# A change to a kernel

A Trainium2 kernel in raw Bass. Each change is traced through the code before it is run; then its result is given, and at the end why.

## The inputs

From the reference program:

~~~python
kernel_name = 'mk_metaformer_d2_conv_nchw128_r4_d44d09'
~~~

The reference program's inputs, by name, type and shape:

~~~text
x: float32 [8, 32, 24, 24]
L0_conv_W_trans: float32 [96, 32]
L0_ffn_gate_w: float32 [16, 32]
L0_ffn_gate_b: float32 [16]
L0_ffn_weight1: float32 [16, 33, 128]
L0_ffn_weight2: float32 [16, 129, 32]
L1_conv_Wconv: float32 [32, 32]
L1_conv_bconv: float32 [32]
L1_conv_Wa: float32 [81, 81]
L1_conv_ba: float32 [81]
L1_conv_Wb: float32 [81, 81]
L1_conv_bb: float32 [81]
L1_conv_Wc: float32 [81, 81]
L1_conv_bc: float32 [81]
L1_ffn_ffn_w1: float32 [33, 19, 32, 128]
L1_ffn_ffn_b1: float32 [33, 19, 128]
L1_ffn_ffn_w2: float32 [33, 19, 128, 32]
L1_ffn_ffn_b2: float32 [33, 19, 32]
L1_ffn_wq: float32 [33, 19, 32, 32]
L1_ffn_wk: float32 [33, 19, 32, 32]
L1_ffn_wv: float32 [33, 19, 32, 32]
L1_ffn_wo: float32 [33, 19, 32, 32]
L1_ffn_attn_mask: bool [33, 19]
L1_ffn_ffn_mask: bool [33, 19]
~~~

## The kernel

This version passes the check below. Parts that the changes do not touch are left out, as marked.

~~~python
from contextlib import ExitStack
import concourse.bass as bass
import numpy as np
from concourse import mybir
B, C, HH, WW = 8, 32, 24, 24
S = HH * WW
P = 128
TB = P // C
T = B // TB
HS = S // 2
HEADS, HD, NBR = 4, C // 4, 9
PW = WW + 2
QS = S // 4
TRI = 3
E_, H1, K_ = 16, 128, 8
SC_, NCH = 96, S // 96
FULL, TAIL = S // P, S % P
R, NP = 9, 3
R2, NPT = R * R, NP * NP
RV = HH // NP
V2 = RV * RV
BAND = NP * V2
GRP = P // NPT
NGRP = -(-B * C // GRP)
GW = GRP * NPT
NB_, NOPS = 33, 19
MWORDS = -(-NB_ * NOPS // 4)
NONE = 4 * 1000
INV = 1.0 / R
_COLS = [("idn", P), ("cen", P), ("mean", T * 32), ("heads", T * P), ("hsum", T * 32), ("own", TB), ("blk", GW),
         ("ebias", P), ("obias", P), ("iop", NOPS), ("istep", NB_)]
OFF, _o = {}, 0
for _n, _w in _COLS:
    OFF[_n] = (_o, _o + _w)
    _o += _w
NCST = _o
def constant_table():
    t = np.zeros((P, NCST), np.float32)
    p = np.arange(P)
    def put(name, a):
        t[:a.shape[0], OFF[name][0]:OFF[name][0] + a.shape[1]] = a
# ... lines 42 to 61 left out
    put("ebias", (e[:, None] == p[None, :] // B).astype(np.float32))
    put("obias", (e[:, None] == p[None, :] % E_).astype(np.float32))
    put("iop", np.arange(NOPS, dtype=np.float32)[None, :])
    put("istep", 4 * NOPS * np.arange(NB_, dtype=np.float32)[None, :])
    return t
def row_table():
    return 4 * np.arange(NB_ * NOPS, dtype=np.float32)[None, :]
def metaformer(nc, x, L0_conv_W_trans, L0_ffn_gate_w, L0_ffn_gate_b, L0_ffn_weight1, L0_ffn_weight2,
               L1_conv_Wconv, L1_conv_bconv, L1_conv_Wa, L1_conv_ba, L1_conv_Wb, L1_conv_bb, L1_conv_Wc,
# ... lines 71 to 73 left out
    ALU, ACT, AX = mybir.AluOpType, mybir.ActivationFunctionType, mybir.AxisListType
    ctx = ExitStack()
    with ctx:
        def sb(name, shape, dt=f32):
            return ctx.enter_context(nc.sbuf_tensor(name, shape, dt))
        def sem(name):
            return ctx.enter_context(nc.semaphore(name))
        cst = sb("cst", [P, NCST])
        def con(name, rows=P, first=0):
            return cst[first:first + rows, OFF[name][0]:OFF[name][1]]
        idn = con("idn")
        prods = sb("prods", [P, T, NBR + 1, S])
        x_in = prods[:, :, NBR, :]
        xs = [None] + [sb(f"x{i}", [P, T, S]) for i in (1, 2, 3)]
        sq = sb("sq", [P, T, S])
        xc = sb("xc", [P, T, S])
        std = sb("std", [P, QS])
        rstd = sb("rstd", [P, QS])
        spread = sb("spread", [P, T, 4, P])
        y = sb("y", [P, T, S])
        q_sb = sb("q_sb", [P, T, S])
        kpad = sb("kpad", [P, T, HH + 2, PW])
        vpad = sb("vpad", [P, T, HH + 2, PW])
        w_nat = sb("w_nat", [96, C])
        gw_nat = sb("gw_nat", [E_, C])
        wc_nat = sb("wc_nat", [C, C])
        qkv_bd = sb("qkv_bd", [P, 3, P])
        gate_bd = sb("gate_bd", [P, TB * E_])
        conv_bd = sb("conv_bd", [P, P])
        att = sb("att", [P, NBR, QS])
        attn = sb("attn", [P, NBR, QS])
        rtile = sb("rtile", [P, 4, QS])
        smax2 = sb("smax2", [P, 2, QS])
        smax = sb("smax", [P, QS])
        ssum = sb("ssum", [P, QS])
        srec = sb("srec", [P, QS])
        gb = sb("gb", [P, 1])
        logit = sb("logit", [P, S])
# ... lines 112 to 154 left out
        both = sb("both", [1, NB_ * NOPS])
# ... lines 156 to 167 left out
        h0 = prods[0:C, 1, 0:B, :]
        hb = xc[0:C, 0, 0:S]
        qT_ = xc[0:C, 1, 0:S]
        kT_ = prods[0:C, 0, 0, :]
        vk = q_sb[0:SC_, 0, 0:NCH * C].rearrange("k (c d) -> k c d", c=NCH)
        qi = sb("qi", [C, SC_])
        nmax = sb("nmax", [SC_, 2])
        prow = prods[0:SC_, 0, 1, :]
        arow = prods[0:SC_, 0, 2, :]
        rsum = sb("rsum", [SC_, 1])
        rrec = sb("rrec", [SC_, 1])
        aT = q_sb[0:SC_, 1, :].rearrange("k (c q) -> k c q", c=NCH)
        oT = prods[0:C, 0, 3, :]
        aw = sb("aw", [C, 4, C])
        PS = ctx.enter_context(nc.psum_tensor("PS", [P, 8, 512], f32))
        x_ld = [sem(f"x_ld{i}") for i in range(3)]
        c0_in, c1_in, c2_in, gb_ld, w_ld, wconv_ld, ew_ld, mask_ld, out_st = (
            sem(n) for n in ("c0_in", "c1_in", "c2_in", "gb_ld", "w_ld", "wconv_ld", "ew_ld", "mask_ld", "out_st"))
        border0, sq_set, eps_set, bd_zero, xT_ones, code_st = (
            sem(n) for n in ("border0", "sq_set", "eps_set", "bd_zero", "xT_ones", "code_st"))
        wT_done, wT_copied, mab_done, mab_copied, spread_zero, spread_rdy = (
            sem(n) for n in ("wT_done", "wT_copied", "mab_done", "mab_copied", "spread_zero", "spread_rdy"))
        xc_rdy, xc_copied, sq_rdy, var_rdy, std_rdy, rstd_rdy, rwide_rdy, y_rdy = (
            sem(n) for n in ("xc_rdy", "xc_copied", "sq_rdy", "var_rdy", "std_rdy", "rstd_rdy", "rwide_rdy", "y_rdy"))
        qkv_done, qkv_rdy, prod_rdy, gprod_rdy, score_rdy, smax_rdy, sdiff_rdy, sexp_rdy, ssum_rdy = (
            sem(n) for n in ("qkv_done", "qkv_rdy", "prod_rdy", "gprod_rdy", "score_rdy", "smax_rdy", "sdiff_rdy", "sexp_rdy",
                             "ssum_rdy"))
        wide_rdy, wide_used, pair_rdy, trio_rdy, scaled_rdy, attn_rdy, tail_rdy = (
            sem(n) for n in ("wide_rdy", "wide_used", "pair_rdy", "trio_rdy", "scaled_rdy", "attn_rdy", "tail_rdy"))
        total_rdy, x1_half, acc_rdy, x1_rdy, x2_rdy, x3_rdy = (
            sem(n) for n in ("total_rdy", "x1_half", "acc_rdy", "x1_rdy", "x2_rdy", "x3_rdy"))
        logit_done, logit_rdy, yT_done, yT_rdy, top_rdy, ntop_rdy, rest_rdy, mine_rdy, prob_rdy, prec_rdy = (
            sem(n) for n in ("logit_done", "logit_rdy", "yT_done", "yT_rdy", "top_rdy", "ntop_rdy", "rest_rdy",
                             "mine_rdy", "prob_rdy", "prec_rdy"))
        pick_rdy, pickT_done, pickT_rdy, pool_done, pool_dve, pool_act, hid_done, hid_rdy, hidT_done, hidT_rdy = (
            sem(n) for n in ("pick_rdy", "pickT_done", "pickT_rdy", "pool_done", "pool_dve", "pool_act", "hid_done",
                             "hid_rdy", "hidT_done", "hidT_rdy"))
        eo_done, eo_rdy, eoT_done, eobd_rdy, scat_done = (
            sem(n) for n in ("eo_done", "eo_rdy", "eoT_done", "eobd_rdy", "scat_done"))
        pT_done, xT_rdy, u_done, u_rdy, gram_done, gram_rdy, cval_rdy, yv_done, yv_rdy, back_done = (
            sem(n) for n in ("pT_done", "xT_rdy", "u_done", "u_rdy", "gram_done", "gram_rdy", "cval_rdy", "yv_done",
                             "yv_rdy", "back_done"))
        late_rdy, next_rdy, h_upd, row_done, ctl_step, ctrl_rdy, fw_ld, aw_ld = (
            sem(n) for n in ("late_rdy", "next_rdy", "h_upd", "row_done", "ctl_step", "ctrl_rdy", "fw_ld", "aw_ld"))
        fw1_ld = [sem(f"fw1_ld{j}") for j in range(TB)]
        fb1_ld, x3b_rdy, fw_free, f1_done, relu_rdy, z_done, fin_rdy = (
            sem(n) for n in ("fb1_ld", "x3b_rdy", "fw_free", "f1_done", "relu_rdy", "z_done", "fin_rdy"))
        waited = sem("waited")
        at_pe, at_dve, at_act = (sem(n) for n in ("at_pe", "at_dve", "at_act"))
        def half(t, first=0):
            return PS[:, first + 2 * t:first + 2 * t + 2, 0:HS]
        XB, VB = (0, 4, 0, 0), (4, 0, 4, 4)
        def cut(a, t):
            return a[:, t, 0:S].rearrange("p (g s) -> p g s", g=2)
        def patches(a, i):
            return a.rearrange("p (r i c j) -> p i j r c", r=RV, i=NP, c=RV)[:, i, :, :, :]
        def band(first, i):
            return PS[:, first + i // 2, (i % 2) * BAND:(i % 2 + 1) * BAND].rearrange("p (j r c) -> p j r c", j=NP, r=RV)
        def rows24(a):
            return a.rearrange("p g (r c) -> p g r c", c=WW)
        def inner(a, t):
            return a[:, t, 1:1 + HH, 1:1 + WW].rearrange("p (g r) c -> p g r c", g=2)
        QKV = [(0, 0, 0), (1, 0, 4), (0, 1, 2), (1, 1, 6), (2, 0, 0), (2, 1, 2)]
        WIDE_BANK = (4, 0)
        NDVE = 6
        WIDE = T * NBR // TRI
        last_w = (B * C - (NGRP - 1) * GRP) * NPT
        QUADS = [(g, min(4, NGRP - g)) for g in range(0, NGRP, 4)]
        GRAM_BANK = [0, 1, 2, 3, 4]
        CVAL_BANK = [5, 6, 7, 0, 1]
        YV_BANK = [5, 6, 7, 2, 3]
        BACK_BANK = [0, 4]
        HID_BANK = (0, 2, 6)
        PAIRS = -(-NPT // 2)
        APE_I, ADVE_I, AACT_I = 3, 7, 1
        APE_B, ADVE_B, AACT_B = 2 + NCH * APE_I, 3 + NCH * ADVE_I, NCH * AACT_I
        FW_DMAS = 16 * 2
        ADVE_R = 1 + B * ADVE_B
        def pool_src(j, e):
            a = PS[j * C:(j + 1) * C, 3, 0:2 * TB * E_].rearrange("c (t b g e) -> c b e g t", t=T, b=TB, e=TB)
            return a[:, j, e, :, :]
        def pool_dst(j, e):
            a = pool_bd[e * C:(e + 1) * C, :, :].rearrange("c g (e t b) -> c e b g t", e=TB, t=T)
            return a[:, e, j, :, :]
        x_sem = (None, x1_rdy, x2_rdy, x3_rdy)
        y_sem = (y_rdy, y_rdy, y_rdy, h_upd)
        def patch_pair(a, i):
            n = min(2, NPT - 2 * i)
            return a.rearrange("k (b p) -> k p b", p=NPT)[:, 2 * i:2 * i + n, :]
        def gw_of(g):
            return GW if g < NGRP - 1 else last_w
        def wait_for(eng, signal, value):
            eng.wait_ge(signal, value)
            if not isinstance(value, int):
                eng.sem_inc(waited, 1)
        def band_add(vec, t, i):
            px = slice(i * BAND, (i + 1) * BAND)
            return vec.tensor_tensor(patches(y[:, t, :], i), xs[3][:, t, px].rearrange("p (j r c) -> p j r c", j=NP, r=RV),
                                     h[:, t, px].rearrange("p (j r c) -> p j r c", j=NP, r=RV), ALU.add)
        def final_add(vec, t):
            for i in range(NP):
                last = band_add(vec, t, i)
            last.then_inc(fin_rdy, 1)
        block = ctx.enter_context(nc.Block())
        @block.sync
        def _(sp):
            for g in range(2):
                sp.dma_start(cut(x_in, 0)[:, g, :], x[0:TB].rearrange("b c h w -> (b c) (h w)")[:, g * HS:(g + 1) * HS]).then_inc(x_ld[g], 16)
            sp.dma_start(w_nat[:, :], L0_conv_W_trans).then_inc(w_ld, 16)
            sp.dma_start(gw_nat[:, :], L0_ffn_gate_w).then_inc(w_ld, 16)
            sp.dma_start(wc_nat[:, :], L1_conv_Wconv).then_inc(w_ld, 16)
            sp.dma_start(cst[:, OFF["mean"][0]:OFF["hsum"][0]], consts[:, OFF["mean"][0]:OFF["hsum"][0]]).then_inc(c1_in, 16)
            sp.dma_start(cst[:, OFF["hsum"][0]:], consts[:, OFF["hsum"][0]:]).then_inc(c2_in, 16)
            sp.dma_start(gb[:, :], L0_ffn_gate_b.rearrange("(o e) -> o e", o=1).to_broadcast([B, E_]).unsqueeze(2)).then_inc(gb_ld, 16)
            sp.dma_start(mask32[0:1, 0, :], L1_ffn_attn_mask).then_inc(mask_ld, 16)
            sp.dma_start(mask32[0:1, 1, :], L1_ffn_ffn_mask).then_inc(mask_ld, 16)
            sp.dma_start(rowc[:, :], row_codes).then_inc(mask_ld, 16)
            for i, (w, b) in enumerate(((L1_conv_Wa, L1_conv_ba), (L1_conv_Wb, L1_conv_bb), (L1_conv_Wc, L1_conv_bc))):
                dst = (wa, wb, wc)[i]
                sp.dma_start(dst[:, 0:V2].rearrange("o (r c) -> o r c", r=RV),
                             w.rearrange("o (r c) -> o r c", r=R)[:, 0:RV, 0:RV]).then_inc(wconv_ld, 16)
                sp.dma_start(dst[:, V2:V2 + 1], b.rearrange("(p o) -> p o", o=1)).then_inc(wconv_ld, 16)
            for j in range(TB):
                sp.dma_start(bc_rows[:, j * C:(j + 1) * C], L1_conv_bconv.partition_broadcast(V2)).then_inc(wconv_ld, 16)
            for e in range(TB):
                sp.dma_start(ew1[e * C:(e + 1) * C, :, :],
                             L0_ffn_weight1[e::TB, 0:C, :].rearrange("g c h -> c g h")).then_inc(ew_ld, 16)
            sp.dma_start(eb1[:, :], L0_ffn_weight1[:, C, :]).then_inc(ew_ld, 16)
            sp.dma_start(ew2[:, :, :], L0_ffn_weight2[:, 0:H1, :].rearrange("e h c -> h e c")).then_inc(ew_ld, 16)
            sp.dma_start(eb2[:, :], L0_ffn_weight2[:, H1, :]).then_inc(ew_ld, 16)
            steps, cr, row_no = (sp.alloc_register(n) for n in ("sp_steps", "sp_code", "sp_row"))
            sp.reg_mov(steps, 0)
            sp.wait_ge(border0, 1)
            sp.wait_ge(ctrl_rdy, 1)
            sp.reg_load(cr, ctrl[0:1, 0:1])
            with sp.While(lambda: sp.snap(cr) < NONE):
                c_ = sp.snap(cr, min_val=0, max_val=4 * NB_ * NOPS - 1)
                sp.reg_mov(row_no, c_ >> 2)
                rw = sp.snap(row_no, min_val=0, max_val=NB_ * NOPS - 1)
                def of_step(w):
                    if len(w.shape) == 4:
                        return w.rearrange("b o c d -> (b o) c d")[bass.ds(rw, 1), :, :].rearrange("o c d -> (o c) d")
                    return w.rearrange("b o c -> (b o) c")[bass.ds(rw, 1), :].rearrange("o c -> c o")
                with sp.If((c_ & 2) > 0):
                    for i, w in enumerate((L1_ffn_wq, L1_ffn_wk, L1_ffn_wv, L1_ffn_wo)):
                        sp.dma_start(aw[:, i, :], of_step(w)).then_inc(aw_ld, 16)
                with sp.If((c_ & 1) > 0):
                    wait_for(sp, fw_free, sp.snap(steps, min_val=0, max_val=NB_) + 1)
                    for j in range(TB):
                        sp.dma_start(fw1[j * C:(j + 1) * C, j, :], of_step(L1_ffn_ffn_w1)).then_inc(fw1_ld[j], 16)
                        if j == 0:
                            sp.dma_start(fb1[:, :], of_step(L1_ffn_ffn_b1)).then_inc(fb1_ld, 16)
                    sp.dma_start(fw2[:, :], of_step(L1_ffn_ffn_w2)).then_inc(fw_ld, 16)
                    sp.dma_start(fb2[:, :], of_step(L1_ffn_ffn_b2).unsqueeze(0).to_broadcast([TB, C, 1])).then_inc(fw_ld, 16)
                sp.reg_add(steps, steps, 1)
                wait_for(sp, ctrl_rdy, sp.snap(steps) + 1)
                sp.reg_load(cr, ctrl[0:1, 0:1])
            done = T * sp.snap(steps, min_val=0, max_val=NB_)
            for t in range(T):
                wait_for(sp, fin_rdy, done + t + 1)
                sp.dma_start(out[t * TB:(t + 1) * TB].rearrange("b c h w -> (b c) (h w)"), y[:, t, :]).then_inc(out_st, 16)
            sp.wait_ge(out_st, 16 * T)
        @block.gpsimd
        def _(pool):
            nc.gpsimd.memset(sq[:, 0, 0:HS], 0.0).then_inc(sq_set, 1)
            nc.gpsimd.memset(eps6[:, :], 1e-6)
            nc.gpsimd.memset(tab[:, :], 0.0)
            nc.gpsimd.memset(eps5[:, :], 1e-5).then_inc(eps_set, 1)
            nc.gpsimd.memset(qkv_bd[:, :, :], 0.0)
            nc.gpsimd.memset(gate_bd[:, :], 0.0)
            nc.gpsimd.memset(conv_bd[:, :], 0.0).then_inc(bd_zero, 1)
            nc.gpsimd.memset(kpad[:, :, :, :], 0.0)
            nc.gpsimd.memset(pool_bd[:, :, :], 0.0)
# ... lines 341 to 350 left out
            for t in range(T):
                pool.wait_ge(qkv_rdy, 2 * t + 2)
                for n in range(NDVE, NBR):
                    dy, dx = divmod(n, 3)
                    nc.gpsimd.tensor_tensor(prods[:, t, n, :].rearrange("p (r c) -> p r c", c=WW),
                                            q_sb[:, t, :].rearrange("p (r c) -> p r c", c=WW),
                                            kpad[:, t, dy:dy + HH, dx:dx + WW], ALU.mult).then_inc(gprod_rdy, 1)
            pool.wait_ge(ssum_rdy, 2)
            nc.gpsimd.tensor_tensor(attn[:, :, :], att[:, :, :], srec[:, :].unsqueeze(1).to_broadcast([P, NBR, QS]),
                                    ALU.mult).then_inc(attn_rdy, 1)
            def trio(u):
                t, m3 = divmod(u, NBR // TRI)
                a, c = prods[:, t, m3 * TRI, :], prods[:, t, m3 * TRI + 2, :]
                pool.wait_ge(pair_rdy, u + 1)
                nc.gpsimd.tensor_tensor(a, a, c, ALU.add).then_inc(trio_rdy, 1)
                pool.wait_ge(trio_rdy, u + 1)
                return a
# ... lines 368 to 389 left out
            pool.wait_ge(code_st, 6)
            nc.gpsimd.tensor_tensor(bits, bits, anyf[:, :], ALU.mult).then_inc(code_st, 1)
            pool.wait_ge(code_st, 7)
            nc.gpsimd.tensor_scalar(bits, bits, float(NONE), None, ALU.add).then_inc(code_st, 1)
# ... lines 394 to 398 left out
        def _(pe):
            def keep_clock(n, bank):
                for i in range(n):
                    nc.tensor.matmul(PS[:, bank, 0:HS], sq[:, 0, 0:P], sq[:, 0, 0:HS], start=True, stop=True)
            def centre(i, src, t):
                for g in range(2):
                    pe.wait_ge(*((x_ld[(g, 2)[t]], 16) if i == 0 else (x_sem[i], t + 1)))
                    nc.tensor.matmul(PS[:, XB[i] + 2 * t + g, 0:HS], con("cen"), cut(src, t)[:, g, :],
                                     start=True, stop=True).then_inc(xc_rdy, 1)
            def variances(i):
                mean = con("mean").rearrange("p (t m) -> p t m", t=T)
                for t in range(T):
                    for q in range(4):
                        if q % 2 == 0:
                            pe.wait_ge(sq_rdy, 2 * (T * i + t) + q // 2 + 1)
                        last = nc.tensor.matmul(PS[32 * q:32 * q + 32, VB[i], 0:QS], mean[:, t, :], sq[:, t, q * QS:(q + 1) * QS],
                                                start=(t == 0), stop=(t == T - 1), skip_group_check=True)
                last.then_inc(var_rdy, 1)
                keep_clock(2, VB[i] + 1)
            def widen(i):
                pe.wait_ge(rstd_rdy, i + 1)
                if i == 0:
                    pe.wait_ge(spread_rdy, 1)
                for t in range(T):
                    for q in range(4):
                        if i == 0 and t == 1 and q == 2:
                            pe.wait_ge(wT_copied, 2)
                        last = nc.tensor.matmul(PS[:, VB[i] + 2 * t + q // 2, (q % 2) * QS:(q % 2 + 1) * QS], spread[:, t, q, :],
                                                rstd[:, :], start=True, stop=True)
                    last.then_inc(rwide_rdy, 1)
            def layernorm(i, src):
                for t in range(T):
                    centre(i, src, t)
                variances(i)
                widen(i)
            pe.wait_ge(sq_set, 1)
            keep_clock(3, 7)
            pe.wait_ge(c0_in, 16)
            centre(0, x_in, 0)
            centre(0, x_in, 1)
            pe.wait_ge(w_ld, 16 * 3)
            nc.tensor.transpose(PS[0:C, 7, 0:96], w_nat[:, :], idn[0:96, 0:96])
            nc.tensor.transpose(PS[0:C, 7, 96:96 + E_], gw_nat[:, :], idn[0:E_, 0:E_])
            nc.tensor.transpose(PS[0:C, 7, 112:112 + C], wc_nat[:, :], idn[0:C, 0:C]).then_inc(wT_done, 1)
            pe.wait_ge(c1_in, 16)
            variances(0)
            widen(0)
            def qkv_product(i):
                w, t, bank = QKV[i]
                pe.wait_ge(y_rdy, t + 1)
                for g in range(2):
                    last = nc.tensor.matmul(PS[:, bank + g, 0:HS], qkv_bd[:, w, :], cut(y, t)[:, g, :], start=True, stop=True)
                last.then_inc(qkv_done, 1)
            for i in range(4):
                qkv_product(i)
            pe.wait_ge(c2_in, 16)
            pe.wait_ge(qkv_rdy, 2)
            hsum = con("hsum").rearrange("p (t m) -> p t m", t=T)
            for t in range(T):
                if t == 1:
                    pe.wait_ge(wconv_ld, 16 * 10)
                    nc.tensor.matmul(PS[0:V2 + 1, 7, 0:V2 + 1], wa[:, :], wb[:, :], start=True, stop=True)
                    nc.tensor.transpose(PS[0:V2 + 1, 7, P:P + R2], wc[:, :], idn[0:R2, 0:R2]).then_inc(mab_done, 1)
                for n in range(NBR):
                    if t == 0 and n == 2 * TRI:
                        pe.wait_ge(qkv_rdy, 4)
                    if n < NDVE:
                        pe.wait_ge(prod_rdy, NDVE * t + n + 1)
                    else:
                        pe.wait_ge(gprod_rdy, (NBR - NDVE) * t + n - NDVE + 1)
                    for q in range(4):
                        last = nc.tensor.matmul(PS[32 * q:32 * q + 32, 4 + n // TRI, (n % TRI) * QS:(n % TRI + 1) * QS],
                                                hsum[:, t, :], prods[:, t, n, q * QS:(q + 1) * QS],
                                                start=(t == 0 and n % TRI == 0), stop=(t == T - 1), skip_group_check=True)
                    if t == T - 1 and n % TRI == TRI - 1:
                        last.then_inc(score_rdy, 1)
            qkv_product(4)
            qkv_product(5)
            pe.wait_ge(mab_copied, 1)
            for u in range(WIDE):
                t, m = divmod(u, NBR // TRI)
                base = WIDE_BANK[u % 2]
                if t == 0:
                    pe.wait_ge(sexp_rdy, m + 1)
                else:
                    pe.wait_ge(attn_rdy, 1)
                if u == 1:
                    pe.wait_ge(qkv_rdy, 6)
                if u >= 2:
                    pe.wait_ge(wide_used, u - 1)
                for q in (3, 0, 1, 2):
                    if u == 0 and q < NBR // TRI:
                        pe.wait_ge(sdiff_rdy, q + 1)
                    last = nc.tensor.matmul(PS[:, base + q, 0:TRI * QS], spread[:, t, q, :],
                                            (att, attn)[t][:, m * TRI:(m + 1) * TRI, :], start=True, stop=True)
                if u in (1, 2):
                    pe.wait_ge(ssum_rdy, 2)
                    for q in range(4):
                        last = nc.tensor.matmul(PS[:, base + q, TRI * QS:TRI * QS + QS // 2], spread[:, 0, q, :],
                                                srec[:, (u - 1) * QS // 2:u * QS // 2], start=True, stop=True, skip_group_check=True)
                last.then_inc(wide_rdy, 1)
            pe.wait_ge(wide_used, WIDE - 1)
            def centre_part(t, src, first=False, last=False):
                for g in range(2):
                    done = nc.tensor.matmul(PS[:, XB[1] + 2 * t + g, 0:HS], con("cen"), src[:, g * HS:(g + 1) * HS],
                                            start=first, stop=last, skip_group_check=True)
                    if last:
                        done.then_inc(xc_rdy, 1)
            centre_part(0, x_in[:, 0, :], first=True)
            pe.wait_ge(scaled_rdy, 1)
            centre_part(0, prods[:, 0, 0, :], last=True)
            pe.wait_ge(acc_rdy, 3)
            centre_part(1, prods[:, 1, 1, :], first=True)
            pe.wait_ge(tail_rdy, TRI)
            centre_part(1, prods[:, 1, NBR - 1, :])
            pe.wait_ge(total_rdy, 2)
            centre_part(1, prods[:, 1, 4, :], last=True)
            variances(1)
            widen(1)
            for t in range(T):
                pe.wait_ge(y_rdy, T + t + 1)
                for g in range(2):
                    last = nc.tensor.matmul(PS[64 * t:64 * t + 64, 4 + g, 0:HS], gate_bd[:, :], cut(y, t)[:, g, :],
                                            start=True, stop=True)
            last.then_inc(logit_done, 1)
            for c in range(FULL + 1):
                w = P if c < FULL else TAIL
                for t in range(T):
                    last = nc.tensor.transpose(PS[0:w, c // 2, ((c % 2) * T + t) * P:((c % 2) * T + t + 1) * P],
                                               y[:, t, c * P:c * P + w], idn)
                if c % 2 or c == FULL:
                    last.then_inc(yT_done, 1)
# ... lines 531 to 557 left out
            pe.wait_ge(hid_rdy, 1)
            nc.tensor.transpose(PS[:, 1, 0:P], hid[:, :], idn).then_inc(hidT_done, 1)
            keep_clock(1, 4)
            pe.wait_ge(hidT_rdy, 1)
# ... lines 562 to 566 left out
            pe.wait_ge(eo_rdy, 1)
            nc.tensor.transpose(PS[:, 3, 256:256 + C], eoutT[:, :], idn[0:C, 0:C]).then_inc(eoT_done, 1)
            keep_clock(1, 4)
            pe.wait_ge(eobd_rdy, 1)
# ... lines 571 to 576 left out
            def pixels_out(i):
                for t in range(T):
                    pe.wait_ge(y_rdy, 2 * T + t + 1)
                    for p in range(2 * i, min(2 * i + 2, NPT)):
                        last = nc.tensor.matmul(PS[0:V2, i, ((p % 2) * T + t) * P:((p % 2) * T + t + 1) * P],
                                                y[:, t, p * V2:(p + 1) * V2], conv_bd[:, :],
                                                start=True, stop=True, skip_group_check=True)
                last.then_inc(pT_done, 1)
            def mab_product(i):
                pe.wait_ge(xT_rdy, i + 1)
                n = min(2, NPT - 2 * i)
                nc.tensor.matmul(PS[:, (5 + i) % 8, 0:n * T * P], mab[:, :], patch_pair(xT, i), start=True, stop=True).then_inc(u_done, 1)
# ... lines 589 to 593 left out
            def cval_products(k):
                g0, n = QUADS[k]
                for i in range(n):
                    w = gw_of(g0 + i)
                    cols = slice((g0 + i) * GW, (g0 + i) * GW + w)
                    nc.tensor.matmul(PS[0:w, CVAL_BANK[k], i * V2:(i + 1) * V2], xT[:, cols], wcT[:, :], start=True, stop=True)
            def gram_products(k):
                g0, n = QUADS[k]
                for i in range(n):
                    w = gw_of(g0 + i)
                    cols = slice((g0 + i) * GW, (g0 + i) * GW + w)
                    last = nc.tensor.matmul(PS[0:w, GRAM_BANK[k], i * GW:i * GW + w], xT[:, cols], uT[:, cols], start=True, stop=True)
                last.then_inc(gram_done, 1)
            def gram_quad(k):
                cval_products(k)
                gram_products(k)
            def yv_quad(k):
                g0, n = QUADS[k]
                pe.wait_ge(gram_rdy, k + 1)
                pe.wait_ge(cval_rdy, k + 1)
                for i in range(n):
                    w = gw_of(g0 + i)
                    last = nc.tensor.matmul(PS[0:V2, YV_BANK[k], i * GW:i * GW + w], cval[0:w, g0 + i, :],
                                            gram[0:w, g0 + i, 0:w], start=True, stop=True)
                last.then_inc(yv_done, 1)
# ... lines 619 to 637 left out
            def first_token(h_, bank):
                nc.tensor.transpose(PS[0:1, bank, 0:C], h_[0:C, 0, 0:1], idn[0:C, 0:C]).then_inc(row_done, 1)
            pe.wait_ge(x3_rdy, 1)
            first_token(xs[3], 6)
# ... lines 642 to 649 left out
            def second(t, nf):
                wait_for(pe, relu_rdy, nf * B + (t + 1) * TB)
                for i in range(NP):
                    for j in range(TB):
                        last = nc.tensor.matmul(PS[j * C:(j + 1) * C, 4 + 2 * t + i // 2, (i % 2) * BAND:(i % 2 + 1) * BAND], fw2[:, :],
                                                relu_h[:, t * TB + j, i * BAND:(i + 1) * BAND], start=True, stop=True,
                                                skip_group_check=True)
                last.then_inc(z_done, 1)
# ... lines 658 to 660 left out
            keep_clock(1, 1)
            pe.wait_ge(xc_copied, 4 * T)
            with pe.While(lambda: pe.snap(cr) < NONE):
                c_ = pe.snap(cr, min_val=0, max_val=4 * NB_ * NOPS - 1)
# ... lines 665 to 731 left out
        def _(act):
            act.dma_start(cst[:, 0:OFF["mean"][0]], consts[:, 0:OFF["mean"][0]]).then_inc(c0_in, 16)
            act.dma_start(x_in[:, 1, :], x[TB:B].rearrange("b c h w -> (b c) (h w)")).then_inc(x_ld[2], 16)
            def layernorm(i, eps):
                def squares(t):
                    for g in range(2):
                        act.wait_ge(xc_rdy, 2 * (T * i + t) + g + 1)
                        nc.scalar.activation(cut(sq, t)[:, g, :], PS[:, XB[i] + 2 * t + g, 0:HS], ACT.Square).then_inc(sq_rdy, 1)
                def keep(t):
                    nc.scalar.copy(cut(xc, t), half(t, XB[i])).then_inc(xc_copied, 1)
                squares(0)
                keep(0)
                squares(1)
                act.wait_ge(var_rdy, i + 1)
                nc.scalar.activation(std[:, :], PS[:, VB[i], 0:QS], ACT.Sqrt, bias=eps[:, :]).then_inc(std_rdy, 1)
                keep(1)
            def load_table(f):
                nc.scalar.activation(tab[:, :], tab[:, :], f)
# ... lines 750 to 754 left out
            def qkv_out(i):
                w, t, bank = QKV[i]
                act.wait_ge(qkv_done, i + 1)
                src = PS[:, bank:bank + 2, 0:HS]
                if w == 0:
                    nc.scalar.copy(cut(q_sb, t), src).then_inc(qkv_rdy, 1)
                else:
                    nc.scalar.copy(inner((kpad, vpad)[w - 1], t), rows24(src)).then_inc(qkv_rdy, 1)
            for i in range(4):
                qkv_out(i)
# ... lines 765 to 798 left out
            def cval_quad(k):
                g0, n = QUADS[k]
                act.wait_ge(gram_done, k + 1)
                full = n if g0 + n < NGRP else n - 1
                last = nc.scalar.copy(cval[:, g0:g0 + full, :],
                                      PS[0:GW, CVAL_BANK[k], 0:full * V2].rearrange("p (g c) -> p g c", c=V2))
                if full < n:
                    last = nc.scalar.copy(cval[0:last_w, NGRP - 1, :], PS[0:last_w, CVAL_BANK[k], full * V2:n * V2])
                last.then_inc(cval_rdy, 1)
            def yv_copy(k):
                g0, n = QUADS[k]
                act.wait_ge(yv_done, k + 1)
                w = (n - 1) * GW + gw_of(g0 + n - 1)
                nc.scalar.copy(yvT[:, g0 * GW:g0 * GW + w], PS[0:V2, YV_BANK[k], 0:w]).then_inc(yv_rdy, 1)
# ... lines 813 to 824 left out
            with act.While(lambda: act.snap(cr) < NONE):
                c_ = act.snap(cr, min_val=0, max_val=4 * NB_ * NOPS - 1)
                with act.If((c_ & 2) > 0):
                    na = act.snap(runs_a, min_val=0, max_val=NB_)
                    with act.Fori(0, B) as b:
                        with act.Fori(0, NCH) as i:
                            wait_for(act, at_dve, na * ADVE_R + 1 + b * ADVE_B + 2 + i * ADVE_I + 3)
                            nc.scalar.activation(prow[:, :].rearrange("p (g s) -> p g s", g=2), PS[0:SC_, 0:2, 0:HS], ACT.Exp,
                                                 scale=C ** -0.5, bias=nmax[:, 1:2], accum_out=rsum[:, :]).then_inc(at_act, 1)
                    act.reg_add(runs_a, runs_a, 1)
                with act.If((c_ & 1) > 0):
                    nf = act.snap(runs_f, min_val=0, max_val=NB_)
                    load_table(ACT.Relu)
                    wait_for(act, fb1_ld, nf * 16 + 16)
                    for k in range(B):
                        for g in range(2):
                            wait_for(act, f1_done, nf * (2 * B) + 2 * k + g + 1)
                            last = nc.scalar.activation(relu_h[:, k, g * HS:(g + 1) * HS], PS[:, HID_BANK[k % 3] + g, 0:HS],
                                                        ACT.Relu, bias=fb1[:, :])
                        last.then_inc(relu_rdy, 1)
                    act.reg_add(runs_f, runs_f, 1)
                act.reg_add(steps, steps, 1)
                wait_for(act, ctrl_rdy, act.snap(steps, min_val=1, max_val=NB_) + 1)
                act.reg_load(cr, ctrl[0:1, 0:1])
        @block.vector
        def _(dve):
            nc.vector.memset(spread[:, :, :, :], 0.0).then_inc(spread_zero, 1)
            dve.wait_ge(spread_zero, 1)
            dve.wait_ge(c1_in, 16)
            for q in range(4):
                rows = slice(32 * q, 32 * q + 32)
                last = nc.vector.tensor_copy(spread[rows, :, q, :], con("heads", 32, 32 * q).rearrange("p (t m) -> p t m", t=T))
            last.then_inc(spread_rdy, 1)
            dve.wait_ge(bd_zero, 1)
            dve.wait_ge(wT_done, 1)
            for j in range(TB):
                rows = slice(j * C, (j + 1) * C)
                last = nc.vector.tensor_copy(qkv_bd[rows, :, j * C:(j + 1) * C], PS[0:C, 7, 0:96].rearrange("p (s o) -> p s o", s=3))
            last.then_inc(wT_copied, 1)
            def layernorm(i, dst):
                dve.wait_ge(std_rdy, i + 1)
                nc.vector.reciprocal(rstd[:, :], std[:, :]).then_inc(rstd_rdy, 1)
                if i == 0:
                    for j in range(TB):
                        rows = slice(j * C, (j + 1) * C)
                        nc.vector.tensor_copy(gate_bd[rows, j * E_:(j + 1) * E_], PS[0:C, 7, 96:96 + E_])
                        last = nc.vector.tensor_copy(conv_bd[rows, j * C:(j + 1) * C], PS[0:C, 7, 112:112 + C])
                    last.then_inc(wT_copied, 1)
                for t in range(T):
                    dve.wait_ge(xc_copied, T * i + t + 1)
                    dve.wait_ge(rwide_rdy, T * i + t + 1)
                    nc.vector.tensor_tensor(cut(dst, t), half(t, VB[i]), cut(xc, t), ALU.mult).then_inc(y_sem[i], 1)
            layernorm(0, y)
            for t in range(T):
                for n in range(NDVE):
                    dy, dx = divmod(n, 3)
                    if n == 0:
                        dve.wait_ge(qkv_rdy, 2 * t + 2)
                    nc.vector.tensor_tensor(prods[:, t, n, :].rearrange("p (r c) -> p r c", c=WW),
                                            q_sb[:, t, :].rearrange("p (r c) -> p r c", c=WW),
                                            kpad[:, t, dy:dy + HH, dx:dx + WW], ALU.mult).then_inc(prod_rdy, 1)
            dve.wait_ge(mab_done, 1)
            dve.wait_ge(xT_ones, 2)
            nc.vector.tensor_copy(mab[0:V2 + 1, 0:V2 + 1], PS[0:V2 + 1, 7, 0:V2 + 1])
            nc.vector.tensor_copy(wcT[0:V2 + 1, :].rearrange("k (r c) -> k r c", r=RV),
                                  PS[0:V2 + 1, 7, P:P + R2].rearrange("k (r c) -> k r c", r=R)[:, 0:RV, 0:RV]).then_inc(mab_copied, 1)
            dve.wait_ge(score_rdy, 2)
            nc.vector.tensor_reduce(smax2[:, 0, :], PS[:, 4:6, 0:TRI * QS].rearrange("p b (m s) -> p s b m", s=QS), AX.XY, ALU.max)
            dve.wait_ge(score_rdy, 3)
            nc.vector.tensor_reduce(smax2[:, 1, :], PS[:, 6, 0:TRI * QS].rearrange("p (m s) -> p s m", s=QS), AX.X,
                                    ALU.max).then_inc(smax_rdy, 1)
            dve.wait_ge(smax_rdy, 1)
            nc.vector.tensor_tensor(smax[:, :], smax2[:, 0, :], smax2[:, 1, :], ALU.max).then_inc(smax_rdy, 1)
            dve.wait_ge(smax_rdy, 2)
            part = [P, TRI, QS]
            for m in range(NBR // TRI):
                nc.vector.tensor_tensor(att[:, m * TRI:(m + 1) * TRI, :], PS[:, 4 + m, 0:TRI * QS].rearrange("p (m s) -> p m s", s=QS),
                                        smax[:, :].unsqueeze(1).to_broadcast(part), ALU.subtract).then_inc(sdiff_rdy, 1)
            dve.wait_ge(sexp_rdy, 3)
            nc.vector.tensor_reduce(ssum[:, :], att[:, :, :].rearrange("p n s -> p s n"), AX.X, ALU.add).then_inc(ssum_rdy, 1)
            dve.wait_ge(ssum_rdy, 1)
            nc.vector.reciprocal(srec[:, :], ssum[:, :]).then_inc(ssum_rdy, 1)
            dve.wait_ge(ssum_rdy, 2)
            def spread_product(u, m):
                t, m3 = divmod(u, NBR // TRI)
                dy, dx = divmod(m3 * TRI + m, 3)
                base = WIDE_BANK[u % 2]
                return nc.vector.tensor_tensor(
                    prods[:, t, m3 * TRI + m, :].rearrange("p (q r c) -> p q r c", q=4, c=WW),
                    PS[:, base:base + 4, m * QS:(m + 1) * QS].rearrange("p q (r c) -> p q r c", c=WW),
                    vpad[:, t, dy:dy + HH, dx:dx + WW].rearrange("p (q r) c -> p q r c", q=4), ALU.mult)
            dve.wait_ge(qkv_rdy, 6)
            for u in range(WIDE - 1):
                t, m3 = divmod(u, NBR // TRI)
# ... lines 919 to 929 left out
                if u == NBR // TRI:
                    dve.wait_ge(acc_rdy, 2)
                    nc.vector.tensor_tensor(prods[:, 0, 0, :], prods[:, 0, 0, :], rtile[:, :, :].rearrange("p q s -> p (q s)"),
                                            ALU.mult).then_inc(scaled_rdy, 1)
            dve.wait_ge(wide_rdy, WIDE)
            for m in range(TRI):
# ... lines 936 to 950 left out
            dve.wait_ge(top_rdy, 1)
            nc.vector.tensor_scalar(ntop[:, :], top8[:, 0:1], -1.0, None, ALU.mult).then_inc(ntop_rdy, 1)
            nc.vector.match_replace(rest[:, :], top8[:, :], logit[:, :], -3e38).then_inc(rest_rdy, 1)
            dve.wait_ge(rest_rdy, 1)
# ... lines 955 to 958 left out
            dve.wait_ge(mine_rdy, 1)
            nc.vector.scalar_tensor_tensor(pick[:, :], prob[:, :], prec[:, :], ismine[:, :], ALU.mult, ALU.mult).then_inc(pick_rdy, 1)
            for i, (n, w) in enumerate(((FULL, P), (1, TAIL))):
                dve.wait_ge(pickT_done, i + 1)
# ... lines 963 to 975 left out
            nc.vector.tensor_tensor(eout_bd[:, :, :], PS[:, 3, 256:256 + C].unsqueeze(1).to_broadcast([P, TB, C]),
                                    con("own").unsqueeze(2).to_broadcast([P, TB, C]), ALU.mult).then_inc(eobd_rdy, 1)
            dve.wait_ge(x1_half, 1)
            dve.wait_ge(x1_rdy, 1)
# ... lines 980 to 1016 left out
            CTL = 6
            def choose(n, bank, add_tile0=False):
# ... lines 1019 to 1022 left out
                if add_tile0:
                    band_add(nc.vector, 0, 0)
                wait_for(dve, ctl_step, base + 1)
                nc.vector.max_index(ridx[:, :], rmax[:, :], token).then_inc(ctl_step, 1)
                if add_tile0:
                    band_add(nc.vector, 0, 1)
                wait_for(dve, ctl_step, base + 2)
                nc.vector.tensor_copy(opf[:, :], ridx[:, 0:1]).then_inc(ctl_step, 1)
                if add_tile0:
                    band_add(nc.vector, 0, 2).then_inc(fin_rdy, 1)
                wait_for(dve, ctl_step, base + 3)
                nc.vector.tensor_scalar(hot[:, :], con("iop", 1), opf[:, :], None, ALU.is_equal).then_inc(ctl_step, 1)
                wait_for(dve, ctl_step, base + 4)
                nc.vector.tensor_tensor(csel[:, :, :], code[:, :, :], hot[:, :].unsqueeze(1).to_broadcast([1, NB_, NOPS]),
                                        ALU.mult).then_inc(ctl_step, 1)
                wait_for(dve, ctl_step, base + 5)
                nc.vector.tensor_reduce(cand[:, :], csel[:, :, :], AX.X, ALU.add).then_inc(ctl_step, 1)
                wait_for(dve, ctl_step, base + 6)
                nc.vector.tensor_reduce(ctrl[:, 0:1], cand[:, :], AX.X, ALU.min).then_inc(ctrl_rdy, 1)
                nc.vector.tensor_reduce(nextf[:, :], cand[:, :], AX.X, ALU.min).then_inc(next_rdy, 1)
            def strike_out(n):
                wait_for(dve, next_rdy, n + 1)
                nc.vector.tensor_scalar(late[:, :], con("istep", 1), nextf[:, :], float(NONE), ALU.is_le, ALU.mult).then_inc(late_rdy, 1)
                wait_for(dve, late_rdy, 2 * n + 1)
                nc.vector.tensor_tensor(code[:, :, :], code[:, :, :], late[:, :].unsqueeze(2).to_broadcast([1, NB_, NOPS]),
                                        ALU.add).then_inc(late_rdy, 1)
                wait_for(dve, late_rdy, 2 * n + 2)
# ... lines 1050 to 1068 left out
            with dve.While(lambda: dve.snap(cr) < NONE):
                strike_out(dve.snap(steps, min_val=0, max_val=NB_))
                c_ = dve.snap(cr, min_val=0, max_val=4 * NB_ * NOPS - 1)
                with dve.If((c_ & 2) > 0):
# ... lines 1073 to 1077 left out
                    with dve.Fori(0, B) as b:
# ... lines 1079 to 1086 left out
                        with dve.Fori(0, NCH) as i:
# ... lines 1088 to 1091 left out
                            wait_for(dve, at_pe, pi + 1)
                            nc.vector.tensor_reduce(nmax[:, 0:1], PS[0:SC_, 0:2, 0:HS], AX.XY, ALU.max, negate=True).then_inc(at_dve, 1)
                            wait_for(dve, at_dve, di + 2)
                            nc.vector.tensor_scalar(nmax[:, 1:2], nmax[:, 0:1], C ** -0.5, None, ALU.mult).then_inc(at_dve, 1)
                            wait_for(dve, at_act, (na * B + b) * AACT_B + i + 1)
                            nc.vector.reciprocal(rrec[:, :], rsum[:, :]).then_inc(at_dve, 1)
                            wait_for(dve, at_dve, di + 4)
                            nc.vector.tensor_scalar(arow[:, :], prow[:, :], rrec[:, :], None, ALU.mult).then_inc(at_dve, 1)
                            wait_for(dve, at_pe, pi + 2)
                            nc.vector.tensor_copy(aT[:, :, :].rearrange("k (g c) q -> k g (c q)", g=2), PS[0:SC_, 2:4, 0:HS]).then_inc(at_dve, 1)
                            wait_for(dve, at_pe, pi + 3)
                            nc.vector.tensor_copy(oT[:, bass.ds(i * SC_, SC_)], PS[0:C, 5, 0:SC_]).then_inc(at_dve, 1)
                        wait_for(dve, at_pe, p0 + APE_B)
                        nc.vector.tensor_copy(h0[:, bass.ds(b, 1), :].rearrange("c b (g s) -> c (b g) s", g=2), PS[0:C, 6:8, 0:HS]).then_inc(at_dve, 1)
                    dve.wait_ge(fin_rdy, T)
                    wait_for(dve, at_dve, na * ADVE_R + ADVE_R)
# ... lines 1108 to 1127 left out
def kernel(**inputs):
# ... lines 1129 to 1132 left out
    for name, a in inputs.items():
# ... lines 1134 to 1139 left out
        args[name] = nc.dram_tensor("in_" + name, a.shape, mybir.dt.from_np(a.dtype), kind="ExternalInput").ap()
    arrays["consts"] = constant_table()
    args["consts"] = nc.dram_tensor("consts", (P, NCST), mybir.dt.float32, kind="ExternalInput").ap()
    arrays["row_codes"] = row_table()
    args["row_codes"] = nc.dram_tensor("row_codes", (1, NB_ * NOPS), mybir.dt.float32, kind="ExternalInput").ap()
    args["out"] = nc.dram_tensor("result", (B, C, HH, WW), mybir.dt.float32, kind="ExternalOutput").ap()
# ... lines 1146 to 1148 left out
~~~

## The check

Each version is built for the chip and then run in the instruction-level simulator with its race detector on. The run must end, and the outputs must be finite and agree with the reference within bounds. A version can fail by a data race, a semaphore race, a deadlock, NaN or inf, wrong values, a read of memory that it has not written, or a refusal by the build. The simulator fills memory that was never written with NaN and refuses most reads of bytes that still belong to an earlier tile.

## Change 1, to the kernel above

~~~diff
--- before.py
+++ after.py
@@ -89,7 +89,6 @@
         xc = sb("xc", [P, T, S])
         std = sb("std", [P, QS])
         rstd = sb("rstd", [P, QS])
-        spread = sb("spread", [P, T, 4, P])
         y = sb("y", [P, T, S])
         q_sb = sb("q_sb", [P, T, S])
         kpad = sb("kpad", [P, T, HH + 2, PW])
@@ -185,8 +184,8 @@
             sem(n) for n in ("c0_in", "c1_in", "c2_in", "gb_ld", "w_ld", "wconv_ld", "ew_ld", "mask_ld", "out_st"))
         border0, sq_set, eps_set, bd_zero, xT_ones, code_st = (
             sem(n) for n in ("border0", "sq_set", "eps_set", "bd_zero", "xT_ones", "code_st"))
-        wT_done, wT_copied, mab_done, mab_copied, spread_zero, spread_rdy = (
-            sem(n) for n in ("wT_done", "wT_copied", "mab_done", "mab_copied", "spread_zero", "spread_rdy"))
+        wT_done, wT_copied, mab_done, mab_copied = (
+            sem(n) for n in ("wT_done", "wT_copied", "mab_done", "mab_copied"))
         xc_rdy, xc_copied, sq_rdy, var_rdy, std_rdy, rstd_rdy, rwide_rdy, y_rdy = (
             sem(n) for n in ("xc_rdy", "xc_copied", "sq_rdy", "var_rdy", "std_rdy", "rstd_rdy", "rwide_rdy", "y_rdy"))
         qkv_done, qkv_rdy, prod_rdy, gprod_rdy, score_rdy, smax_rdy, sdiff_rdy, sexp_rdy, ssum_rdy = (
@@ -216,6 +215,12 @@
         at_pe, at_dve, at_act = (sem(n) for n in ("at_pe", "at_dve", "at_act"))
         def half(t, first=0):
             return PS[:, first + 2 * t:first + 2 * t + 2, 0:HS]
+        def quarters(a, t):
+            return a[:, t, 0:S].rearrange("p (q s) -> p q s", q=4)
+        def wide(t, first):
+            return PS[:, first:first + 4, t * QS:(t + 1) * QS]
+        def band_of(t, q):
+            return cst[32 * q:32 * q + 32, OFF["heads"][0] + P * t:OFF["heads"][0] + P * (t + 1)]
         XB, VB = (0, 4, 0, 0), (4, 0, 4, 4)
         def cut(a, t):
             return a[:, t, 0:S].rearrange("p (g s) -> p g s", g=2)
@@ -228,6 +233,7 @@
         def inner(a, t):
             return a[:, t, 1:1 + HH, 1:1 + WW].rearrange("p (g r) c -> p g r c", g=2)
         QKV = [(0, 0, 0), (1, 0, 4), (0, 1, 2), (1, 1, 6), (2, 0, 0), (2, 1, 2)]
+        WT = HS
         WIDE_BANK = (4, 0)
         NDVE = 6
         WIDE = T * NBR // TRI
@@ -417,14 +423,10 @@
                 keep_clock(2, VB[i] + 1)
             def widen(i):
                 pe.wait_ge(rstd_rdy, i + 1)
-                if i == 0:
-                    pe.wait_ge(spread_rdy, 1)
                 for t in range(T):
                     for q in range(4):
-                        if i == 0 and t == 1 and q == 2:
-                            pe.wait_ge(wT_copied, 2)
-                        last = nc.tensor.matmul(PS[:, VB[i] + 2 * t + q // 2, (q % 2) * QS:(q % 2 + 1) * QS], spread[:, t, q, :],
-                                                rstd[:, :], start=True, stop=True)
+                        last = nc.tensor.matmul(PS[:, VB[i] + q, t * QS:(t + 1) * QS], band_of(t, q), rstd[32 * q:32 * q + 32, :],
+                                                start=True, stop=True, skip_group_check=True)
                     last.then_inc(rwide_rdy, 1)
             def layernorm(i, src):
                 for t in range(T):
@@ -437,21 +439,26 @@
             centre(0, x_in, 0)
             centre(0, x_in, 1)
             pe.wait_ge(w_ld, 16 * 3)
-            nc.tensor.transpose(PS[0:C, 7, 0:96], w_nat[:, :], idn[0:96, 0:96])
-            nc.tensor.transpose(PS[0:C, 7, 96:96 + E_], gw_nat[:, :], idn[0:E_, 0:E_])
-            nc.tensor.transpose(PS[0:C, 7, 112:112 + C], wc_nat[:, :], idn[0:C, 0:C]).then_inc(wT_done, 1)
+            pe.wait_ge(xc_copied, 1)
+            nc.tensor.transpose(PS[0:C, 0, WT:WT + 96], w_nat[:, :], idn[0:96, 0:96]).then_inc(wT_done, 1)
             pe.wait_ge(c1_in, 16)
             variances(0)
+            pe.wait_ge(xc_copied, 2)
+            nc.tensor.transpose(PS[0:C, 3, WT:WT + E_], gw_nat[:, :], idn[0:E_, 0:E_])
+            nc.tensor.transpose(PS[0:C, 3, WT + E_:WT + E_ + C], wc_nat[:, :], idn[0:C, 0:C]).then_inc(wT_done, 1)
             widen(0)
             def qkv_product(i):
                 w, t, bank = QKV[i]
                 pe.wait_ge(y_rdy, t + 1)
+                if i == 0:
+                    pe.wait_ge(wT_copied, 1)
+                if i == 2:
+                    pe.wait_ge(wT_copied, 2)
                 for g in range(2):
                     last = nc.tensor.matmul(PS[:, bank + g, 0:HS], qkv_bd[:, w, :], cut(y, t)[:, g, :], start=True, stop=True)
                 last.then_inc(qkv_done, 1)
             for i in range(4):
                 qkv_product(i)
-            pe.wait_ge(c2_in, 16)
             pe.wait_ge(qkv_rdy, 2)
             hsum = con("hsum").rearrange("p (t m) -> p t m", t=T)
             for t in range(T):
@@ -489,13 +496,14 @@
                 for q in (3, 0, 1, 2):
                     if u == 0 and q < NBR // TRI:
                         pe.wait_ge(sdiff_rdy, q + 1)
-                    last = nc.tensor.matmul(PS[:, base + q, 0:TRI * QS], spread[:, t, q, :],
-                                            (att, attn)[t][:, m * TRI:(m + 1) * TRI, :], start=True, stop=True)
+                    last = nc.tensor.matmul(PS[:, base + q, 0:TRI * QS], band_of(t, q),
+                                            (att, attn)[t][32 * q:32 * q + 32, m * TRI:(m + 1) * TRI, :], start=True, stop=True)
                 if u in (1, 2):
                     pe.wait_ge(ssum_rdy, 2)
                     for q in range(4):
-                        last = nc.tensor.matmul(PS[:, base + q, TRI * QS:TRI * QS + QS // 2], spread[:, 0, q, :],
-                                                srec[:, (u - 1) * QS // 2:u * QS // 2], start=True, stop=True, skip_group_check=True)
+                        last = nc.tensor.matmul(PS[:, base + q, TRI * QS:TRI * QS + QS // 2], band_of(0, q),
+                                                srec[32 * q:32 * q + 32, (u - 1) * QS // 2:u * QS // 2],
+                                                start=True, stop=True, skip_group_check=True)
                 last.then_inc(wide_rdy, 1)
             pe.wait_ge(wide_used, WIDE - 1)
             def centre_part(t, src, first=False, last=False):
@@ -848,32 +856,26 @@
                 act.reg_load(cr, ctrl[0:1, 0:1])
         @block.vector
         def _(dve):
-            nc.vector.memset(spread[:, :, :, :], 0.0).then_inc(spread_zero, 1)
-            dve.wait_ge(spread_zero, 1)
-            dve.wait_ge(c1_in, 16)
-            for q in range(4):
-                rows = slice(32 * q, 32 * q + 32)
-                last = nc.vector.tensor_copy(spread[rows, :, q, :], con("heads", 32, 32 * q).rearrange("p (t m) -> p t m", t=T))
-            last.then_inc(spread_rdy, 1)
             dve.wait_ge(bd_zero, 1)
             dve.wait_ge(wT_done, 1)
             for j in range(TB):
                 rows = slice(j * C, (j + 1) * C)
-                last = nc.vector.tensor_copy(qkv_bd[rows, :, j * C:(j + 1) * C], PS[0:C, 7, 0:96].rearrange("p (s o) -> p s o", s=3))
+                last = nc.vector.tensor_copy(qkv_bd[rows, :, j * C:(j + 1) * C], PS[0:C, 0, WT:WT + 96].rearrange("p (s o) -> p s o", s=3))
             last.then_inc(wT_copied, 1)
             def layernorm(i, dst):
                 dve.wait_ge(std_rdy, i + 1)
                 nc.vector.reciprocal(rstd[:, :], std[:, :]).then_inc(rstd_rdy, 1)
-                if i == 0:
-                    for j in range(TB):
-                        rows = slice(j * C, (j + 1) * C)
-                        nc.vector.tensor_copy(gate_bd[rows, j * E_:(j + 1) * E_], PS[0:C, 7, 96:96 + E_])
-                        last = nc.vector.tensor_copy(conv_bd[rows, j * C:(j + 1) * C], PS[0:C, 7, 112:112 + C])
-                    last.then_inc(wT_copied, 1)
                 for t in range(T):
                     dve.wait_ge(xc_copied, T * i + t + 1)
                     dve.wait_ge(rwide_rdy, T * i + t + 1)
-                    nc.vector.tensor_tensor(cut(dst, t), half(t, VB[i]), cut(xc, t), ALU.mult).then_inc(y_sem[i], 1)
+                    nc.vector.tensor_tensor(quarters(dst, t), wide(t, VB[i]), quarters(xc, t), ALU.mult).then_inc(y_sem[i], 1)
+                if i == 0:
+                    dve.wait_ge(wT_done, 2)
+                    for j in range(TB):
+                        rows = slice(j * C, (j + 1) * C)
+                        nc.vector.tensor_copy(gate_bd[rows, j * E_:(j + 1) * E_], PS[0:C, 3, WT:WT + E_])
+                        last = nc.vector.tensor_copy(conv_bd[rows, j * C:(j + 1) * C], PS[0:C, 3, WT + E_:WT + E_ + C])
+                    last.then_inc(wT_copied, 1)
             layernorm(0, y)
             for t in range(T):
                 for n in range(NDVE):
~~~

### Trace

1. The hunks in order.
   - The buffer `spread` [P,T,4,P] is dropped.
   - Semaphores `spread_zero` and `spread_rdy` are dropped; `wT_done` and `wT_copied` stay.
   - Helpers `quarters`, `wide` (four banks, columns `t*QS`) and `band_of` (32 rows of `heads` in `cst`) are added.
   - `WT = HS` = 288 is added.
   - `widen` now writes banks `VB[i]+q`, columns `t*QS:(t+1)*QS`, with 32-row operands; its waits on `spread_rdy` and `wT_copied` go.
   - The weight transposes move from bank 7 to banks 0 and 3, columns from 288, behind `xc_copied` 1 and 2.
   - `qkv_product` gains waits on `wT_copied` 1 (i=0) and 2 (i=2); `pe.wait_ge(c2_in, 16)` goes.
   - The wide score products use `band_of` with 32-row slices of `att`, `attn` and `srec`.
   - DVE loses the `spread` fill and its `c1_in` wait, reads the transposes at the new places, normalises through `wide`/`quarters`, and copies gate/conv weights after that loop.

2. Dropped `spread`: does any printed reader remain? `widen` and both wide-product matmuls were changed to `band_of`, and the DVE fill is gone. The old buffer held `heads` rows 32q..32q+31 in slot q and zero elsewhere, so a 32-row contraction over the same rows gives the same sum. `band_of(t, q)` takes columns `OFF["heads"][0] + P*t` onward, matching the old `(t m)` split. Values agree.

3. Who loads `heads` before PE reads it? The `c1_in` DMA covers `OFF["mean"][0]:OFF["hsum"][0]`, that is `mean` and `heads`. PE executes `pe.wait_ge(c1_in, 16)` before `variances(0)`, ahead of `widen(0)`. The removed DVE wait is not needed for this.

4. Operand legality. Stationary and moving operands both start at partition 32q, one of 0, 32, 64, 96, which the Trainium skill's TensorE page lists as row tile positions. The PSUM page forbids different row tiles in one bank at once. In `widen`, row tile q always writes bank `VB[i]+q`, and in the wide products bank `base+q`, the `srec` extra included. Row tiles stay apart.

5. Transpose into bank 0, columns 288:384. Bank 0 holds the centred tile 0, columns 0:288, read by `squares(0)` and `keep(0)`. PE waits `xc_copied` 1, from `keep(0)`, the last of these readers. Bank 3 columns 288:336 wait for `xc_copied` 2, from `keep(1)`. No clash with ACT.

6. Could these waits deadlock? From PE, `keep(0)` needs only `xc_rdy` 1 and 2, already issued by `centre(0, x_in, 0)`. `keep(1)` follows `var_rdy` 1, and PE runs `variances(0)` before waiting `xc_copied` 2. DVE waits `wT_done` 1, whose transpose precedes variances, then `std_rdy`, then feeds `rstd_rdy` to `widen(0)`. `wT_done` 2 is raised before `widen(0)`. `wT_copied` reaches 1 before layernorm and 2 after it; `qkv_product(2)` waits for 2, and nothing in DVE's path to it needs `qkv_product(2)`. No cycle.

7. Weight copies against products. DVE reads bank 0 for `qkv_bd`; `qkv_product(0)` rewrites banks 0 and 1 after `wT_copied` 1. DVE reads bank 3 for gate and conv; `qkv_product(2)` uses banks 2 and 3 after `wT_copied` 2. The gate/conv reads are closed by that wait.

8. `widen(0)` by hand, VB=4, QS=144.
   - t=0: banks 4, 5, 6, 7, columns 0:144, then `rwide_rdy` 1.
   - t=1: the same banks, columns 144:288, then `rwide_rdy` 2.
   - DVE at t=0 waits `xc_copied` 1 and `rwide_rdy` 1, then reads `wide(0, 4)`, banks 4..7 columns 0:144.

   Does anything hold PE's t=1 matmuls until DVE has finished? PE's only wait in `widen` is `rstd_rdy`, passed once at the top. So PE may write banks 4..7 while DVE reads the same banks on all partitions. The columns differ, but the PSUM page says a collision goes by bank and quadrant, not by address. Before the change t=0 used banks 4, 5 and t=1 used 6, 7. This is an unordered bank conflict, and it recurs in `widen(1)` on banks 0..3.

9. Next reuse of those banks. `QKV[1]` is `(1, 0, 4)`: w=1, t=0, bank 4. `qkv_product(1)` waits `pe.wait_ge(y_rdy, t + 1)`, that is `y_rdy` ≥ 1, and writes `PS[:, bank + g, 0:HS]`: banks 4 and 5, columns 0:288. DVE's second normalisation reads `wide(1, 4)`: banks 4..7, columns 144:288. Are the two ordered? `y_rdy` 1 marks only DVE's t=0 result; the t=1 read signals `y_rdy` 2. PE between them runs `qkv_product(0)`, with `y_rdy` 1 and `wT_copied` 1, the latter raised long before. Neither proves the t=1 read done. The overlap is in bytes: columns 144:288 of banks 4 and 5, written by PE and read by DVE. In the former layout tile 1 lay in banks 6 and 7, and the `y_rdy` 1 wait sufficed. If PE wins, y for tile 1 in quarters 0 and 1 is also wrong.

10. `c2_in`. That DMA carries `hsum` and everything after it, in `cst[:, OFF["hsum"][0]:]`. PE reads `con("hsum")` as the stationary operand of the score matmuls. Remaining waits there are `qkv_rdy`, `prod_rdy`, `gprod_rdy` and, at t=1, `wconv_ld`. None of their printed producers depends on `c2_in`; `c1_in` belongs to an earlier DMA, and `wconv_ld` is waited for only at t=1, after the t=0 score matmuls. Lines left out of ACT and Pool might wait on it, but the first score matmul depends only on the printed DVE product path and on `qkv_rdy` from ACT, whose lines 750–754 are unseen. On the printed code this is another unordered DMA write against a read.

11. Layernorm 1 for completeness: `VB[1]` = 0, `wide` covers banks 0..3 and `XB[1]` = 4 uses banks 4..7. The gate logits follow in banks 4 and 5 behind `y_rdy` T+t+1, with no byte clash. The bank conflict of step 8 stands there.

12. Weighing. Build legality, counts and arithmetic hold; no deadlock was found. The earliest fault is step 8, PE's second half of `widen(0)` against DVE's first read in the same banks. Step 9 is a plain byte overlap that no wait orders, independent of how banks are judged, and step 10 adds an unguarded constant load. A race detector should report a PSUM race before any value comparison. The forecast is failure by a data race.

Verdict before the run: it fails with a data race (chance of passing: 3 in 100).

### Result

The version failed with a data race.

~~~text
PsumBankConflict: PSUM bank conflict (core 0): DVE READ(PS) and the earlier PE WRITE(PS) both use PSUM bank 4, partitions 0-31, and nothing orders them: the earlier instruction is PE instruction #25 and engine DVE is only synchronized with PE instructions through #24.
Prior Instruction I-285 :  PE Matmult out=[dt.float32@PS_set+2192:[[4096, 128], [1, 144]]] in=[dt.float32@rstd_set:[[144, 32], [1, 144]], dt.float32@cst_set+448:[[1078, 32], [1, 128]]] start_tensor_calc=True stop_tensor_calc=True tile_size=(32, 128) tile_position=(0, 0) 
Current Instruction I-1322 : DVE TensorTensor wait:S[rwide_rdy]>=1 out=[dt.float32@y_set:[[1152, 128], [1, 576]]] in=[dt.float32@PS_set+2048:[[4096, 128], [512, 4], [1, 144]], dt.float32@xc_set:[[1152, 128], [1, 576]]] op=AluOpType.mult  update:S[y_rdy]++1
~~~

## Trying a fix

Step 8 found it: I-285, PE #25, is `widen(0)` at t=1, q=0 (+2192 is bank 4, column 144), while I-1322 reads tile 0, synchronized only through #24. DVE needs both increments; steps 9 and 10 need `y_rdy` 2 and `c2_in`.

~~~diff
--- before.py
+++ after.py
@@ -450,5 +450,5 @@
             def qkv_product(i):
                 w, t, bank = QKV[i]
-                pe.wait_ge(y_rdy, t + 1)
+                pe.wait_ge(y_rdy, T if i else 1)
                 if i == 0:
                     pe.wait_ge(wT_copied, 1)
@@ -460,4 +460,5 @@
             for i in range(4):
                 qkv_product(i)
+            pe.wait_ge(c2_in, 16)
             pe.wait_ge(qkv_rdy, 2)
             hsum = con("hsum").rearrange("p (t m) -> p t m", t=T)
@@ -868,5 +869,5 @@
                 for t in range(T):
                     dve.wait_ge(xc_copied, T * i + t + 1)
-                    dve.wait_ge(rwide_rdy, T * i + t + 1)
+                    dve.wait_ge(rwide_rdy, T * i + T)
                     nc.vector.tensor_tensor(quarters(dst, t), wide(t, VB[i]), quarters(xc, t), ALU.mult).then_inc(y_sem[i], 1)
                 if i == 0:
~~~

DVE reads only after all eight `widen` matmuls, which wait for nothing DVE does later, so no cycle arises. `qkv_product(1)` then follows both reads of banks 4 and 5, and `hsum` is loaded before the score matmuls. Counts stay unchanged. The remaining risk is a left-out PE consumer of `h_upd` 1 that writes banks 4 to 7 while DVE reads tile 1; later printed uses look ordered, so passing is likely. Chance of passing: 85 in 100.

The patched version passed the check.

The run confirms that the three edits together pass; no run tested one alone, and the patched version was not run on a chip. It cures the fault: DVE reads either tile only after both tiles' matmuls. It gives up DVE's tile 0 read beside PE's tile 1 matmuls, and `qkv_product(1)` beside the tile 1 read. Moving `last.then_inc(rwide_rdy, 1)` below the t loop, with one DVE wait for `i + 1` per layernorm, would order the same accesses. The `h_upd` risk guessed at left-out lines.

## Why change 1 failed

The rule is that PSUM accesses by two engines must be ordered by bank and quadrant, so separate columns protect nothing. The Trainium skill's PSUM page measures a TensorE write and a VectorE read on one bank and quadrant, disjoint columns included, as `PSUM_COLLISION` with wrong data when they coincide, so the fault is real on the chip too. Before the change, `half(t, VB[i])` gave each tile its own two banks, and one increment per tile sufficed.

The trace in hindsight. Step 8 decided it, and its reading of disjoint columns in one bank held. Step 9's overlap and step 10's missing `c2_in` wait were in the failing version, but the message names neither and no run isolated them. The patched version mends both: `qkv_product(1)` waits for `y_rdy` 2, and `pe.wait_ge(c2_in, 16)` is back. Step 10 leaned partly on left-out ACT and Pool lines, so the printed code does not settle whether the restored wait was needed.

To carry over. When a relayout puts two tiles into column halves of the same PSUM banks, recheck each per-tile signal and each later bank reuse: the first tile's reader can overlap the second tile's writer unless the reader waits for both writes or the second write waits for the reader.
